# A change to a kernel

A Trainium2 kernel in raw Bass. Each change is traced through the code before it is run; then its result is given, and at the end why.

## The inputs

From the reference program:

~~~python
kernel_name = 'mk_dlrm_tower_d1_rec_r8_786a94'
~~~

The reference program's inputs, by name, type and shape:

~~~text
dense_ctx: float32 [2048, 16]
ids: int32 [2048, 27]
tbl_0: float32 [12500, 128]
tbl_1: float32 [12500, 128]
tbl_2: float32 [125000, 128]
tbl_3: float32 [12500, 128]
tbl_4: float32 [1000, 128]
tbl_5: float32 [1250, 128]
tbl_6: float32 [1250, 128]
tbl_7: float32 [12500, 128]
tbl_8: float32 [1250, 128]
tbl_9: float32 [12500, 128]
tbl_10: float32 [1250, 128]
tbl_11: float32 [1250, 128]
tbl_12: float32 [12500, 128]
tbl_13: float32 [1000, 128]
tbl_14: float32 [1250, 128]
tbl_15: float32 [12500, 128]
tbl_16: float32 [1250, 128]
tbl_17: float32 [12500, 128]
tbl_18: float32 [1000, 128]
tbl_19: float32 [1000, 128]
tbl_20: float32 [1250, 128]
tbl_21: float32 [1000, 128]
tbl_22: float32 [1000, 128]
tbl_23: float32 [1000, 128]
tbl_24: float32 [1250, 128]
tbl_25: float32 [1250, 128]
tbl_26: float32 [1250, 128]
W_top1: float32 [367, 512]
b_top1: float32 [512]
W_top2: float32 [512, 256]
b_top2: float32 [256]
W_top3: float32 [256, 1]
~~~

## The kernel

This version passes the check below.

~~~python
from contextlib import ExitStack
import concourse.bass as bass
from concourse import mybir
P = 128
F32 = mybir.dt.float32
F32R = mybir.dt.float32r
I32 = mybir.dt.int32
ONE_HOT = (4, 13, 18, 19, 20, 21, 22, 23)
ROWS_PER_CHUNK = 125
ALU = mybir.AluOpType
ACT = mybir.ActivationFunctionType
def dlrm_tower(nc, dense, ids, idsT, tables, w1, b1, w2, b2, w3, y):
    B, FEATS = ids.shape
    D = tables[0].shape[1]
    DENSE = dense.shape[1]
    H1, H2 = w2.shape
    FLAT = w1.shape[0]
    PAIRS = FEATS * (FEATS - 1) // 2
    assert D == P and FLAT == PAIRS + DENSE
    TILE = P
    TT = 4
    BLOCK = TILE * TT
    BLOCKS = B // BLOCK
    ROWS = 32
    J = P // ROWS
    G = BLOCK // J
    GT = TILE // J
    N = FEATS - 1
    PER_BANK = 4
    GATHERED = [f for f in range(FEATS) if f not in ONE_HOT]
    GF = len(GATHERED)
    QUADS = -(-GF // PER_BANK)
    HALF = BLOCK // 2
    HT = HALF // TILE
    O = len(ONE_HOT)
    R = ROWS_PER_CHUNK
    CHUNKS = [tables[f].shape[0] // R for f in ONE_HOT]
    MAXC = max(CHUNKS)
    GROUP = 2
    GROUPS = [c // GROUP for c in CHUNKS]
    GROUP_AT = [sum(GROUPS[:o]) for o in range(O + 1)]
    GH = GROUP_AT[O]
    SLOTS = 6
    ID_SLOTS = O // 2
    STEPS = O + HT * QUADS
    STAGES = 4
    assert all(tables[f].shape[0] == R * c and c % GROUP == 0 for f, c in zip(ONE_HOT, CHUNKS))
    assert 2 * GH % SLOTS == 0
    UNIT = 2 * PER_BANK
    UNITS = GT // UNIT
    ZB = -(-N // PER_BANK)
    KC = -(-FLAT // P)
    C1 = H1 // P
    C2 = H2 // P
    def quad(q):
        return GATHERED[q * PER_BANK:(q + 1) * PER_BANK]
    assert all(quad(q)[-1] - quad(q)[0] == len(quad(q)) - 1 for q in range(QUADS))
    quads = [(t, q) for t in range(HT) for q in range(QUADS)]
    plan = []
    for o in range(O):
        share = quads[len(quads) * o // O:len(quads) * (o + 1) // O]
        plan += [("quad", *tq) for tq in share] + [("one_hot", o)]
    last_plan = [step for step in plan if step[0] == "quad"]
    assert len(plan) == STEPS and STEPS % 2 == 0
    ctx = ExitStack()
    with ctx:
        def sb(name, shape, dt=F32):
            return ctx.enter_context(nc.sbuf_tensor(name, shape, dt))
        def ps(name, shape):
            return ctx.enter_context(nc.psum_tensor(name, shape, F32))
        def sem(name):
            return ctx.enter_context(nc.semaphore(name))
        idx = sb("idx", [P, TT, FEATS], I32)
        emb = sb("emb", [P, 2, GF, D])
        tbl_parts = sb("tbl_parts", [R, 2, sum(CHUNKS), D], F32R)
        ids_rows = sb("ids_rows", [R, ID_SLOTS, HALF], I32)
        one_hot = sb("one_hot", [R, SLOTS, GROUP, HALF], F32R)
        row_i = sb("row_i", [R, MAXC], I32)
        row_of = sb("row_of", [R, MAXC])
        embT = sb("embT", [P, TT, TILE, ROWS])
        gram = sb("gram", [P, N, G])
        flatT = sb("flatT", [P, KC, BLOCK])
        h1T = sb("h1T", [P, C1, BLOCK])
        y_sb = sb("y_sb", [1, BLOCK])
        w1_sb = sb("w1_sb", [P, KC, H1])
        w2_sb = sb("w2_sb", [P, C1, H2])
        w3_sb = sb("w3_sb", [P, C2])
        b1_sb = sb("b1_sb", [P, C1])
        b2_sb = sb("b2_sb", [P, C2])
        ident = sb("ident", [P, P])
        flat = h1T[:, :, :].rearrange("p c n -> p (c n)")[:, 0:J * FLAT].rearrange("p (j k) -> p j k", j=J)
        h2T = flatT
        embT_feats = embT[:, :, :, :].rearrange("p t c f -> p t f c")
        gram_flat = gram[0:R, :, :].rearrange("p n g -> p (n g)")
        stage = [gram_flat[:, 0:MAXC * D], gram_flat[:, MAXC * D:2 * MAXC * D],
                 h1T[0:R, :, :].rearrange("p c n -> p (c n)")[:, 0:MAXC * D],
                 flatT[0:R, :, :].rearrange("p c n -> p (c n)")[:, 0:MAXC * D]]
        part_at = [sum(CHUNKS[:o]) for o in range(O)]
        embT_ps = [ps(f"embT_ps{i}", [P, 512]) for i in range(2)]
        gram_ps = [ps(f"gram_ps{i}", [P, 2, 512]) for i in range(2)]
        late_ps = [ps(f"late_ps{i}", [P, 512]) for i in range(2)]
        ident_zeroed = sem("ident_zeroed")
        ident_ready = sem("ident_ready")
        pad_zeroed = sem("pad_zeroed")
        weights_loaded = sem("weights_loaded")
        idx_loaded = [sem(f"idx_loaded{t}") for t in range(TT)]
        gathered = [[sem(f"gathered{b}_{q}") for q in range(QUADS)] for b in range(2)]
        gather_allowed = sem("gather_allowed")
        turned = sem("turned")
        rows_numbered = sem("rows_numbered")
        row_of_ready = sem("row_of_ready")
        staged = [sem(f"staged{i}") for i in range(STAGES)]
        high_ready = sem("high_ready")
        low_ready = sem("low_ready")
        ids_loaded = [sem(f"ids_loaded{i}") for i in range(ID_SLOTS)]
        one_hot_built = sem("one_hot_built")
        one_hot_used = sem("one_hot_used")
        embT_ready = sem("embT_ready")
        dotted = sem("dotted")
        gram_ready = sem("gram_ready")
        z_turned = sem("z_turned")
        flat_ready = sem("flat_ready")
        dense_loaded = sem("dense_loaded")
        flat_turned = sem("flat_turned")
        flatT_ready = sem("flatT_ready")
        h1_summed = sem("h1_summed")
        h1_ready = sem("h1_ready")
        h2_summed = sem("h2_summed")
        h2_ready = sem("h2_ready")
        y_summed = sem("y_summed")
        y_ready = sem("y_ready")
        y_stored = sem("y_stored")
        block = ctx.enter_context(nc.Block())
        def each_block(eng, body):
            body(0)
            with eng.Fori(1, BLOCKS - 1) as s:
                body(s)
            body(BLOCKS - 1)
        def last(s):
            return isinstance(s, int) and s == BLOCKS - 1
        def steps(s, half):
            for at, step in enumerate(last_plan if last(s) and half == 1 else plan):
                yield step[0], step[1:], (O + half * STEPS + at) % 2, O + STEPS * (2 * s + half) + at
        def z_after(o):
            return range(min(ZB, 2 * o), min(ZB, 2 * o + 2))
        def following(s, half):
            return (s, 1) if half == 0 else (s + 1, 0)
        def first(s):
            return isinstance(s, int) and s == 0
        @block.sync
        def _(sp):
            def load_idx(s, t):
                if not first(s):
                    sp.wait_ge(turned, QUADS * (TT * (s - 1) + t + 1))
                sp.dma_start(idx[:, t, :], ids[bass.ds(s * BLOCK + t * TILE, TILE), :]).then_inc(idx_loaded[t], 16)
            def load_ids(s, half):
                for o, f in enumerate(ONE_HOT):
                    if not (first(s) and half == 0 and o < ID_SLOTS):
                        sp.wait_ge(one_hot_built, GH * (2 * s + half - (o < ID_SLOTS)) +
                                   GROUP_AT[(o - ID_SLOTS) % O + 1])
                    src = idsT[f:f + 1, bass.ds(s * BLOCK + half * HALF, HALF)].to_broadcast([R, HALF])
                    sp.dma_start(ids_rows[:, o % ID_SLOTS, :], src).then_inc(ids_loaded[o % ID_SLOTS], 16)
            def load_dense(s):
                sp.wait_ge(dotted, UNITS * TT * (s + 1))
                src = dense[bass.ds(s * BLOCK, BLOCK), :].rearrange("(g j) f -> g j f", j=J)
                sp.dma_start(flat[:, :, PAIRS:FLAT], src).then_inc(dense_loaded, 16)
            load_idx(0, 0)
            load_ids(0, 0)
            for t in range(1, TT):
                load_idx(0, t)
            for k in range(KC):
                rows = min(P, FLAT - k * P)
                sp.dma_start(w1_sb[0:rows, k, :], w1[k * P:k * P + rows, :]).then_inc(weights_loaded, 16)
            sp.dma_start(w2_sb[:, :, :], w2.rearrange("(k p) n -> p k n", p=P)).then_inc(weights_loaded, 16)
            sp.dma_start(w3_sb[:, :], w3).then_inc(weights_loaded, 16)
            sp.dma_start(b1_sb[:, :], b1).then_inc(weights_loaded, 16)
            sp.dma_start(b2_sb[:, :], b2).then_inc(weights_loaded, 16)
            load_ids(0, 1)
            with sp.Fori(1, BLOCKS) as s:
                for half in range(2):
                    for t in range(half * HT, (half + 1) * HT):
                        load_idx(s, t)
                    load_ids(s, half)
                    if half == 0:
                        load_dense(s - 1)
            load_dense(BLOCKS - 1)
        @block.gpsimd
        def _(pool):
            pool.memset(ident[:, :], 0.0).then_inc(ident_zeroed, 1)
            pool.wait_ge(ident_zeroed, 1)
            pool.affine_select(out=ident[:, :], in_=ident[:, :], compare_op=ALU.not_equal, fill=1.0, base=0,
                               pattern=[[-1, P]], channel_multiplier=1).then_inc(ident_ready, 1)
            pool.iota(row_i[:, :], pattern=[[R, MAXC]], base=0, channel_multiplier=1).then_inc(rows_numbered, 1)
            def gathers(s):
                for t in range(TT):
                    pool.wait_ge(idx_loaded[t], 16 * (s + 1))
                    for q in range(QUADS):
                        if not (first(s) and t < 2):
                            pool.wait_ge(turned, QUADS * (TT * s + t - 2) + q + 1)
                        pool.sem_inc(gather_allowed, 1)
                        for i, f in enumerate(quad(q)):
                            pool.indirect_dma_start(
                                emb[:, t % 2, q * PER_BANK + i, :], None, tables[f][:, :],
                                bass.IndirectOffsetOnAxis(ap=idx[:, t, f:f + 1], axis=0),
                            ).then_inc(gathered[t % 2][q], 16)
            each_block(pool, gathers)
        @block.tensor
        def _(pe):
            pe.wait_ge(ident_ready, 1)
            pe.wait_ge(pad_zeroed, TT)
            def bank_free(before):
                if not (isinstance(before, int) and before < 2):
                    pe.wait_ge(embT_ready, before - 1)
            def read_one_hot(s, half, o, bank, before):
                bank_free(before)
                if first(s) and half == 0:
                    pe.wait_ge(low_ready, o + 1)
                for i in range(GROUPS[o]):
                    k = GROUP_AT[o] + i
                    pe.wait_ge(one_hot_built, GH * (2 * s + half) + k + 1)
                    for c in range(GROUP):
                        chunk = i * GROUP + c
                        for part in range(2):
                            mm = pe.matmul(embT_ps[bank][:, 0:HALF], tbl_parts[:, part, part_at[o] + chunk, :],
                                           one_hot[:, (half * GH + k) % SLOTS, c, :],
                                           start=(chunk == 0 and part == 0),
                                           stop=(chunk == CHUNKS[o] - 1 and part == 1))
                    mm.then_inc(one_hot_used, 1)
            def turn(s, t, q, bank, before):
                pe.wait_ge(gathered[t % 2][q], 16 * len(quad(q)) * (2 * s + t // 2 + 1))
                bank_free(before)
                for i in range(len(quad(q))):
                    mm = pe.transpose(embT_ps[bank][:, i * P:(i + 1) * P], emb[:, t % 2, q * PER_BANK + i, :],
                                      ident[:, :])
                mm.then_inc(turned, 1)
            def dots(s, t):
                for u in range(UNITS):
                    if not (first(s) and t == 0 and u < 2):
                        pe.wait_ge(gram_ready, UNITS * (TT * s + t) + u - 1)
                    for i in range(UNIT):
                        c = (u * UNIT + i) * J
                        o = gram_ps[u % 2][:, i // PER_BANK, (i % PER_BANK) * J * N:(i % PER_BANK + 1) * J * N]
                        mm = pe.matmul(o, embT[:, t, c:c + J, :], embT[:, t, c:c + J, 1:FEATS],
                                         start=True, stop=True)
                    mm.then_inc(dotted, 1)
            def turn_dots(s, z):
                if z == 0:
                    pe.wait_ge(gram_ready, UNITS * TT * (s + 1))
                    if not first(s):
                        pe.wait_ge(y_ready, s)
                if z >= 2:
                    pe.wait_ge(flat_ready, ZB * s + z - 1)
                for i, n in enumerate(range(z * PER_BANK, min(N, (z + 1) * PER_BANK))):
                    mm = pe.transpose(late_ps[z % 2][:, i * P:(i + 1) * P], gram[:, n, :], ident[:, :])
                mm.then_inc(z_turned, 1)
            def turn_flat(s):
                pe.wait_ge(flat_ready, ZB * (s + 1))
                pe.wait_ge(dense_loaded, 16 * (s + 1))
                for k in range(KC):
                    rows = min(P, FLAT - k * P)
                    if k >= 2:
                        pe.wait_ge(flatT_ready, KC * s + k - 1)
                    for j in range(J):
                        mm = pe.transpose(late_ps[(ZB + k) % 2][0:rows, j * P:(j + 1) * P],
                                            flat[:, j, k * P:k * P + rows], ident[:, :])
                    mm.then_inc(flat_turned, 1)
            def layer1(s):
                pe.wait_ge(flatT_ready, KC * (s + 1))
                for c in range(C1):
                    if c >= 2:
                        pe.wait_ge(h1_ready, C1 * s + c - 1)
                    for k in range(KC):
                        rows = min(P, FLAT - k * P)
                        mm = pe.matmul(late_ps[(ZB + KC + c) % 2][:, :], w1_sb[0:rows, k, c * P:(c + 1) * P],
                                         flatT[0:rows, k, :], start=(k == 0), stop=(k == KC - 1))
                    mm.then_inc(h1_summed, 1)
            def layer2(s):
                pe.wait_ge(h1_ready, C1 * (s + 1))
                for c in range(C2):
                    for k in range(C1):
                        mm = pe.matmul(late_ps[(ZB + KC + C1 + c) % 2][:, :], w2_sb[:, k, c * P:(c + 1) * P],
                                         h1T[:, k, :], start=(k == 0), stop=(k == C1 - 1))
                    mm.then_inc(h2_summed, 1)
            def layer3(s):
                pe.wait_ge(h2_ready, C2 * (s + 1))
                for k in range(C2):
                    mm = pe.matmul(late_ps[(ZB + KC + C1 + C2) % 2][0:1, :], w3_sb[:, k:k + 1], h2T[:, k, :],
                                     start=(k == 0), stop=(k == C2 - 1))
                mm.then_inc(y_summed, 1)
            def body(s):
                for half in range(2):
                    for kind, what, bank, before in steps(s, half):
                        if kind == "quad":
                            turn(s, half * HT + what[0], what[1], bank, before)
                            continue
                        o = what[0]
                        read_one_hot(*following(s, half), o, bank, before)
                        if half == 0 and not first(s):
                            for z in z_after(o):
                                turn_dots(s - 1, z)
                            if o == O - 2:
                                turn_flat(s - 1)
                    behind = 0 if last(s) and half == 1 else 1
                    pe.wait_ge(embT_ready, before - behind + 1)
                    dots(s, half * HT)
                    if not first(s):
                        if half == 0:
                            layer1(s - 1)
                        else:
                            layer2(s - 1)
                    dots(s, half * HT + 1)
                    if half == 1 and not first(s):
                        layer3(s - 1)
                if first(s):
                    pe.wait_ge(weights_loaded, 16 * (KC + 4))
            for o in range(O):
                read_one_hot(0, 0, o, o % 2, o)
            each_block(pe, body)
            for z in range(ZB):
                turn_dots(BLOCKS - 1, z)
            turn_flat(BLOCKS - 1)
            layer1(BLOCKS - 1)
            layer2(BLOCKS - 1)
            layer3(BLOCKS - 1)
        @block.vector
        def _(dve):
            for t in range(TT):
                dve.memset(embT[:, t, :, FEATS:ROWS], 0.0).then_inc(pad_zeroed, 1)
            dve.wait_ge(rows_numbered, 1)
            dve.tensor_copy(row_of[:, :], row_i[:, :]).then_inc(row_of_ready, 1)
            dve.wait_ge(row_of_ready, 1)
            def split_low(o):
                at = slice(part_at[o], part_at[o] + CHUNKS[o])
                raw = stage[o % STAGES][:, 0:CHUNKS[o] * D].rearrange("p (c d) -> p c d", d=D)
                dve.wait_ge(high_ready, o + 1)
                dve.tensor_tensor(tbl_parts[:, 1, at, :], raw, tbl_parts[:, 0, at, :].bitcast(F32),
                                  ALU.subtract).then_inc(low_ready, 1)
            def build(s, half, o):
                dve.wait_ge(ids_loaded[o % ID_SLOTS], 16 * (2 * (2 * s + half) + o // ID_SLOTS + 1))
                for i in range(GROUPS[o]):
                    k = GROUP_AT[o] + i
                    if not (first(s) and half == 0 and k < SLOTS):
                        dve.wait_ge(one_hot_used, GH * (2 * s + half) + k - SLOTS + 1)
                    for c in range(GROUP):
                        chunk = i * GROUP + c
                        done = dve.tensor_scalar(one_hot[:, (half * GH + k) % SLOTS, c, :], ids_rows[:, o % ID_SLOTS, :],
                                                 row_of[:, chunk:chunk + 1], None, ALU.is_equal)
                    done.then_inc(one_hot_built, 1)
            def copy_dots(s, z):
                if z == 0 and not first(s):
                    dve.wait_ge(h2_summed, C2 * s)
                dve.wait_ge(z_turned, ZB * s + z + 1)
                for i, n in enumerate(range(z * PER_BANK + 1, min(N, (z + 1) * PER_BANK) + 1)):
                    at = n * (n - 1) // 2
                    done = dve.tensor_copy(
                        flat[:, :, at:at + n],
                        late_ps[z % 2][:, i * P:(i + 1) * P].rearrange("p (j m) -> p j m", j=J)[:, :, 0:n])
                done.then_inc(flat_ready, 1)
            def body(s):
                for half in range(2):
                    if last(s) and half == 1:
                        break
                    for o in range(O):
                        build(*following(s, half), o)
                        if half == 0 and not first(s) and o >= 1:
                            for z in z_after(o - 1):
                                copy_dots(s - 1, z)
            for o in range(O):
                split_low(o)
                build(0, 0, o)
            each_block(dve, body)
            for z in range(ZB):
                copy_dots(BLOCKS - 1, z)
        @block.scalar
        def _(act):
            SPLIT_AHEAD = 2
            def load_table(o):
                f = ONE_HOT[o]
                act.dma_start(stage[o % STAGES][:, 0:CHUNKS[o] * D].rearrange("p (c d) -> p c d", d=D),
                              tables[f].rearrange("(c p) d -> p c d", p=R)).then_inc(staged[o % STAGES], 16)
            def split_high(o):
                raw = stage[o % STAGES][:, 0:CHUNKS[o] * D].rearrange("p (c d) -> p c d", d=D)
                act.wait_ge(staged[o % STAGES], 16 * (o // STAGES + 1))
                act.copy(tbl_parts[:, 0, part_at[o]:part_at[o] + CHUNKS[o], :], raw).then_inc(high_ready, 1)
            def copy_one_hot(s, half, o, bank):
                act.wait_ge(one_hot_used, GH * (2 * s + half) + GROUP_AT[o + 1])
                act.copy(embT_feats[:, half * HT:(half + 1) * HT, ONE_HOT[o], :],
                         embT_ps[bank][:, 0:HALF].rearrange("p (t c) -> p t c", t=HT)).then_inc(embT_ready, 1)
            def copy_turned(s, t, q, bank):
                n = len(quad(q))
                act.wait_ge(turned, QUADS * (TT * s + t) + q + 1)
                act.copy(embT_feats[:, t, quad(q)[0]:quad(q)[0] + n, :],
                         embT_ps[bank][:, 0:n * P].rearrange("p (f c) -> p f c", f=n)).then_inc(embT_ready, 1)
            def copy_gram(s, t):
                if t == 0 and not first(s):
                    act.wait_ge(z_turned, ZB * s)
                for u in range(UNITS):
                    act.wait_ge(dotted, UNITS * (TT * s + t) + u + 1)
                    g = t * GT + u * UNIT
                    for j in range(J):
                        rows = slice(j * ROWS, (j + 1) * ROWS)
                        src = gram_ps[u % 2][rows, :, 0:PER_BANK * J * N].rearrange(
                            "p b (g j n) -> p b g j n", g=PER_BANK, j=J)[:, :, :, j, :]
                        dst = gram[rows, :, g:g + UNIT].rearrange("p n (b g) -> p b g n", b=2)
                        done = act.copy(dst, src)
                    done.then_inc(gram_ready, 1)
            def copy_flat(s):
                for k in range(KC):
                    rows = min(P, FLAT - k * P)
                    act.wait_ge(flat_turned, KC * s + k + 1)
                    act.copy(flatT[0:rows, k, :], late_ps[(ZB + k) % 2][0:rows, :]).then_inc(flatT_ready, 1)
            def relu1(s):
                for c in range(C1):
                    act.wait_ge(h1_summed, C1 * s + c + 1)
                    act.activation(h1T[:, c, :], late_ps[(ZB + KC + c) % 2][:, :], ACT.Relu,
                                   bias=b1_sb[:, c:c + 1]).then_inc(h1_ready, 1)
            def relu2(s):
                for c in range(C2):
                    act.wait_ge(h2_summed, C2 * s + c + 1)
                    act.activation(h2T[:, c, :], late_ps[(ZB + KC + C1 + c) % 2][:, :], ACT.Relu,
                                   bias=b2_sb[:, c:c + 1]).then_inc(h2_ready, 1)
            def store(s):
                act.wait_ge(y_summed, s + 1)
                if not first(s):
                    act.wait_ge(y_stored, 16 * s)
                act.copy(y_sb[0:1, :].rearrange("a (g j) -> a j g", j=J),
                         late_ps[(ZB + KC + C1 + C2) % 2][0:1, :].rearrange("a (j g) -> a j g", j=J),
                         ).then_inc(y_ready, 1)
                act.wait_ge(y_ready, s + 1)
                act.dma_start(y[bass.ds(s * BLOCK, BLOCK), :].rearrange("n a -> a n"),
                              y_sb[0:1, :]).then_inc(y_stored, 16)
            def body(s):
                for half in range(2):
                    if not (first(s) and half == 0):
                        act.wait_ge(dotted, UNITS * HT * (2 * s + half))
                    for kind, what, bank, _ in steps(s, half):
                        if kind == "quad":
                            copy_turned(s, half * HT + what[0], what[1], bank)
                            continue
                        copy_one_hot(*following(s, half), what[0], bank)
                        if half == 0 and not first(s) and what[0] == O - 2:
                            copy_flat(s - 1)
                    copy_gram(s, half * HT)
                    if not first(s):
                        if half == 0:
                            relu1(s - 1)
                        else:
                            relu2(s - 1)
                    copy_gram(s, half * HT + 1)
                    if half == 1 and not first(s):
                        store(s - 1)
                if first(s):
                    act.wait_ge(weights_loaded, 16 * (KC + 4))
            for o in range(STAGES):
                load_table(o)
            for o in range(SPLIT_AHEAD):
                split_high(o)
            for o in range(O):
                if o + SPLIT_AHEAD < O:
                    split_high(o + SPLIT_AHEAD)
                copy_one_hot(0, 0, o, o % 2)
                if o + STAGES < O:
                    load_table(o + STAGES)
            act.wait_ge(low_ready, O)
            each_block(act, body)
            copy_flat(BLOCKS - 1)
            relu1(BLOCKS - 1)
            relu2(BLOCKS - 1)
            store(BLOCKS - 1)
            act.wait_ge(y_stored, 16 * BLOCKS)
def kernel(**inputs):
    import numpy as np
    import concourse.bacc as bacc
    from concourse.bass_utils import run_bass_kernel_spmd
    arrays = {name: np.ascontiguousarray(a) for name, a in inputs.items()}
    for name in ("b_top1", "b_top2", "W_top3"):
        arrays[name] = np.ascontiguousarray(arrays[name].reshape(-1, P).T)
    arrays["idsT"] = np.ascontiguousarray(arrays["ids"].T)
    nc = bacc.Bacc("TRN2", target_bir_lowering=False, num_devices=1)
    ap = {name: nc.dram_tensor(f"in_{name}", a.shape, mybir.dt.from_np(a.dtype), kind="ExternalInput").ap()
          for name, a in arrays.items()}
    feats = arrays["ids"].shape[1]
    y = nc.dram_tensor("out_y", (arrays["ids"].shape[0], 1), F32, kind="ExternalOutput").ap()
    dlrm_tower(nc, ap["dense_ctx"], ap["ids"], ap["idsT"], [ap[f"tbl_{f}"] for f in range(feats)], ap["W_top1"], ap["b_top1"],
               ap["W_top2"], ap["b_top2"], ap["W_top3"], y)
    r = run_bass_kernel_spmd(nc, [{f"in_{name}": a for name, a in arrays.items()}], core_ids=[0])
    return r.results[0]["out_y"]
~~~

## The check

Each version is built for the chip and then run in the instruction-level simulator with its race detector on. The run must end, and the outputs must be finite and agree with the reference within bounds. A version can fail by a data race, a semaphore race, a deadlock, NaN or inf, wrong values, a read of memory that it has not written, or a refusal by the build. The simulator fills memory that was never written with NaN and refuses most reads of bytes that still belong to an earlier tile.

## Change 1, to the kernel above

~~~diff
--- before.py
+++ after.py
@@ -60,8 +60,12 @@
     for o in range(O):
         share = quads[len(quads) * o // O:len(quads) * (o + 1) // O]
         plan += [("quad", *tq) for tq in share] + [("one_hot", o)]
+    first_plan = [step for step in plan if step[0] == "one_hot"]
     last_plan = [step for step in plan if step[0] == "quad"]
-    assert len(plan) == STEPS and STEPS % 2 == 0
+    PREPARED = 3
+    assert len(plan) == STEPS and O % 2 == 0 and O > PREPARED
+    def place(step):
+        return ("one_hot", step[1] % 2) if step[0] == "one_hot" else ("quad", 0)
     ctx = ExitStack()
     with ctx:
         def sb(name, shape, dt=F32):
@@ -75,8 +79,8 @@
         tbl_parts = sb("tbl_parts", [R, 2, sum(CHUNKS), D], F32R)
         ids_rows = sb("ids_rows", [R, ID_SLOTS, HALF], I32)
         one_hot = sb("one_hot", [R, SLOTS, GROUP, HALF], F32R)
-        row_i = sb("row_i", [R, MAXC], I32)
-        row_of = sb("row_of", [R, MAXC])
+        row_i = sb("row_i", [R, 1], I32)
+        minus_row = sb("minus_row", [R, 1])
         embT = sb("embT", [P, TT, TILE, ROWS])
         gram = sb("gram", [P, N, G])
         flatT = sb("flatT", [P, KC, BLOCK])
@@ -96,7 +100,8 @@
                  h1T[0:R, :, :].rearrange("p c n -> p (c n)")[:, 0:MAXC * D],
                  flatT[0:R, :, :].rearrange("p c n -> p (c n)")[:, 0:MAXC * D]]
         part_at = [sum(CHUNKS[:o]) for o in range(O)]
-        embT_ps = [ps(f"embT_ps{i}", [P, 512]) for i in range(2)]
+        quad_ps = ps("quad_ps", [P, 512])
+        one_hot_ps = ps("one_hot_ps", [P, 2, HALF])
         gram_ps = [ps(f"gram_ps{i}", [P, 2, 512]) for i in range(2)]
         late_ps = [ps(f"late_ps{i}", [P, 512]) for i in range(2)]
         ident_zeroed = sem("ident_zeroed")
@@ -108,7 +113,8 @@
         gather_allowed = sem("gather_allowed")
         turned = sem("turned")
         rows_numbered = sem("rows_numbered")
-        row_of_ready = sem("row_of_ready")
+        minus_row_ready = sem("minus_row_ready")
+        ids_relative = sem("ids_relative")
         staged = [sem(f"staged{i}") for i in range(STAGES)]
         high_ready = sem("high_ready")
         low_ready = sem("low_ready")
@@ -139,8 +145,16 @@
         def last(s):
             return isinstance(s, int) and s == BLOCKS - 1
         def steps(s, half):
-            for at, step in enumerate(last_plan if last(s) and half == 1 else plan):
-                yield step[0], step[1:], (O + half * STEPS + at) % 2, O + STEPS * (2 * s + half) + at
+            mine = last_plan if last(s) and half == 1 else plan
+            history = (first_plan if first(s) and half == 0 else plan) + mine
+            behind = len(history) - len(mine)
+            for at, step in enumerate(mine):
+                same = [k for k in range(behind + at) if place(history[k]) == place(step)]
+                free = O + STEPS * (2 * s + half) + (same[-1] - behind) + 1 if same else None
+                yield step[0], step[1:], free
+        def copied(s, half):
+            mine = last_plan if last(s) and half == 1 else plan
+            return O + STEPS * (2 * s + half) + max(k for k, step in enumerate(mine) if step[0] == "quad") + 1
         def z_after(o):
             return range(min(ZB, 2 * o), min(ZB, 2 * o + 2))
         def following(s, half):
@@ -153,8 +167,9 @@
                 if not first(s):
                     sp.wait_ge(turned, QUADS * (TT * (s - 1) + t + 1))
                 sp.dma_start(idx[:, t, :], ids[bass.ds(s * BLOCK + t * TILE, TILE), :]).then_inc(idx_loaded[t], 16)
-            def load_ids(s, half):
-                for o, f in enumerate(ONE_HOT):
+            def load_ids(s, half, some):
+                for o in some:
+                    f = ONE_HOT[o]
                     if not (first(s) and half == 0 and o < ID_SLOTS):
                         sp.wait_ge(one_hot_built, GH * (2 * s + half - (o < ID_SLOTS)) +
                                    GROUP_AT[(o - ID_SLOTS) % O + 1])
@@ -165,9 +180,10 @@
                 src = dense[bass.ds(s * BLOCK, BLOCK), :].rearrange("(g j) f -> g j f", j=J)
                 sp.dma_start(flat[:, :, PAIRS:FLAT], src).then_inc(dense_loaded, 16)
             load_idx(0, 0)
-            load_ids(0, 0)
+            load_ids(0, 0, range(ID_SLOTS))
             for t in range(1, TT):
                 load_idx(0, t)
+            load_ids(0, 0, range(ID_SLOTS, O))
             for k in range(KC):
                 rows = min(P, FLAT - k * P)
                 sp.dma_start(w1_sb[0:rows, k, :], w1[k * P:k * P + rows, :]).then_inc(weights_loaded, 16)
@@ -175,14 +191,15 @@
             sp.dma_start(w3_sb[:, :], w3).then_inc(weights_loaded, 16)
             sp.dma_start(b1_sb[:, :], b1).then_inc(weights_loaded, 16)
             sp.dma_start(b2_sb[:, :], b2).then_inc(weights_loaded, 16)
-            load_ids(0, 1)
+            load_ids(0, 1, range(O))
             with sp.Fori(1, BLOCKS) as s:
                 for half in range(2):
+                    load_ids(s, half, range(PREPARED))
                     for t in range(half * HT, (half + 1) * HT):
                         load_idx(s, t)
-                    load_ids(s, half)
-                    if half == 0:
+                    if half == 1:
                         load_dense(s - 1)
+                    load_ids(s, half, range(PREPARED, O))
             load_dense(BLOCKS - 1)
         @block.gpsimd
         def _(pool):
@@ -190,7 +207,7 @@
             pool.wait_ge(ident_zeroed, 1)
             pool.affine_select(out=ident[:, :], in_=ident[:, :], compare_op=ALU.not_equal, fill=1.0, base=0,
                                pattern=[[-1, P]], channel_multiplier=1).then_inc(ident_ready, 1)
-            pool.iota(row_i[:, :], pattern=[[R, MAXC]], base=0, channel_multiplier=1).then_inc(rows_numbered, 1)
+            pool.iota(row_i[:, :], pattern=[[0, 1]], base=0, channel_multiplier=-1).then_inc(rows_numbered, 1)
             def gathers(s):
                 for t in range(TT):
                     pool.wait_ge(idx_loaded[t], 16 * (s + 1))
@@ -208,11 +225,11 @@
         def _(pe):
             pe.wait_ge(ident_ready, 1)
             pe.wait_ge(pad_zeroed, TT)
-            def bank_free(before):
-                if not (isinstance(before, int) and before < 2):
-                    pe.wait_ge(embT_ready, before - 1)
-            def read_one_hot(s, half, o, bank, before):
-                bank_free(before)
+            def wait_free(free):
+                if free is not None:
+                    pe.wait_ge(embT_ready, free)
+            def read_one_hot(s, half, o, free):
+                wait_free(free)
                 if first(s) and half == 0:
                     pe.wait_ge(low_ready, o + 1)
                 for i in range(GROUPS[o]):
@@ -221,17 +238,16 @@
                     for c in range(GROUP):
                         chunk = i * GROUP + c
                         for part in range(2):
-                            mm = pe.matmul(embT_ps[bank][:, 0:HALF], tbl_parts[:, part, part_at[o] + chunk, :],
+                            mm = pe.matmul(one_hot_ps[:, o % 2, :], tbl_parts[:, part, part_at[o] + chunk, :],
                                            one_hot[:, (half * GH + k) % SLOTS, c, :],
                                            start=(chunk == 0 and part == 0),
                                            stop=(chunk == CHUNKS[o] - 1 and part == 1))
                     mm.then_inc(one_hot_used, 1)
-            def turn(s, t, q, bank, before):
+            def turn(s, t, q, free):
                 pe.wait_ge(gathered[t % 2][q], 16 * len(quad(q)) * (2 * s + t // 2 + 1))
-                bank_free(before)
+                wait_free(free)
                 for i in range(len(quad(q))):
-                    mm = pe.transpose(embT_ps[bank][:, i * P:(i + 1) * P], emb[:, t % 2, q * PER_BANK + i, :],
-                                      ident[:, :])
+                    mm = pe.transpose(quad_ps[:, i * P:(i + 1) * P], emb[:, t % 2, q * PER_BANK + i, :], ident[:, :])
                 mm.then_inc(turned, 1)
             def dots(s, t):
                 for u in range(UNITS):
@@ -289,19 +305,18 @@
                 mm.then_inc(y_summed, 1)
             def body(s):
                 for half in range(2):
-                    for kind, what, bank, before in steps(s, half):
+                    for kind, what, free in steps(s, half):
                         if kind == "quad":
-                            turn(s, half * HT + what[0], what[1], bank, before)
+                            turn(s, half * HT + what[0], what[1], free)
                             continue
                         o = what[0]
-                        read_one_hot(*following(s, half), o, bank, before)
+                        read_one_hot(*following(s, half), o, free)
                         if half == 0 and not first(s):
                             for z in z_after(o):
                                 turn_dots(s - 1, z)
                             if o == O - 2:
                                 turn_flat(s - 1)
-                    behind = 0 if last(s) and half == 1 else 1
-                    pe.wait_ge(embT_ready, before - behind + 1)
+                    pe.wait_ge(embT_ready, copied(s, half))
                     dots(s, half * HT)
                     if not first(s):
                         if half == 0:
@@ -314,7 +329,7 @@
                 if first(s):
                     pe.wait_ge(weights_loaded, 16 * (KC + 4))
             for o in range(O):
-                read_one_hot(0, 0, o, o % 2, o)
+                read_one_hot(0, 0, o, o - 1 if o >= 2 else None)
             each_block(pe, body)
             for z in range(ZB):
                 turn_dots(BLOCKS - 1, z)
@@ -326,9 +341,6 @@
         def _(dve):
             for t in range(TT):
                 dve.memset(embT[:, t, :, FEATS:ROWS], 0.0).then_inc(pad_zeroed, 1)
-            dve.wait_ge(rows_numbered, 1)
-            dve.tensor_copy(row_of[:, :], row_i[:, :]).then_inc(row_of_ready, 1)
-            dve.wait_ge(row_of_ready, 1)
             def split_low(o):
                 at = slice(part_at[o], part_at[o] + CHUNKS[o])
                 raw = stage[o % STAGES][:, 0:CHUNKS[o] * D].rearrange("p (c d) -> p c d", d=D)
@@ -336,15 +348,16 @@
                 dve.tensor_tensor(tbl_parts[:, 1, at, :], raw, tbl_parts[:, 0, at, :].bitcast(F32),
                                   ALU.subtract).then_inc(low_ready, 1)
             def build(s, half, o):
-                dve.wait_ge(ids_loaded[o % ID_SLOTS], 16 * (2 * (2 * s + half) + o // ID_SLOTS + 1))
+                dve.wait_ge(ids_relative, O * (2 * s + half) + o + 1)
                 for i in range(GROUPS[o]):
                     k = GROUP_AT[o] + i
                     if not (first(s) and half == 0 and k < SLOTS):
                         dve.wait_ge(one_hot_used, GH * (2 * s + half) + k - SLOTS + 1)
                     for c in range(GROUP):
                         chunk = i * GROUP + c
-                        done = dve.tensor_scalar(one_hot[:, (half * GH + k) % SLOTS, c, :], ids_rows[:, o % ID_SLOTS, :],
-                                                 row_of[:, chunk:chunk + 1], None, ALU.is_equal)
+                        done = dve.tensor_scalar(one_hot[:, (half * GH + k) % SLOTS, c, :],
+                                                 ids_rows[:, o % ID_SLOTS, :].bitcast(F32),
+                                                 float(R * chunk), None, ALU.is_equal)
                     done.then_inc(one_hot_built, 1)
             def copy_dots(s, z):
                 if z == 0 and not first(s):
@@ -382,15 +395,24 @@
                 raw = stage[o % STAGES][:, 0:CHUNKS[o] * D].rearrange("p (c d) -> p c d", d=D)
                 act.wait_ge(staged[o % STAGES], 16 * (o // STAGES + 1))
                 act.copy(tbl_parts[:, 0, part_at[o]:part_at[o] + CHUNKS[o], :], raw).then_inc(high_ready, 1)
-            def copy_one_hot(s, half, o, bank):
+            def prepare(s, half, o):
+                act.wait_ge(ids_loaded[o % ID_SLOTS], 16 * (2 * (2 * s + half) + o // ID_SLOTS + 1))
+                ids_of = ids_rows[:, o % ID_SLOTS, :]
+                act.activation(ids_of.bitcast(F32), ids_of, ACT.Identity, bias=minus_row[:, :]).then_inc(ids_relative, 1)
+            def prepare_after(s, half, o):
+                if o + PREPARED < O:
+                    prepare(s, half, o + PREPARED)
+                elif not (last(s) and half == 1):
+                    prepare(*following(s, half), o + PREPARED - O)
+            def copy_one_hot(s, half, o):
                 act.wait_ge(one_hot_used, GH * (2 * s + half) + GROUP_AT[o + 1])
                 act.copy(embT_feats[:, half * HT:(half + 1) * HT, ONE_HOT[o], :],
-                         embT_ps[bank][:, 0:HALF].rearrange("p (t c) -> p t c", t=HT)).then_inc(embT_ready, 1)
-            def copy_turned(s, t, q, bank):
+                         one_hot_ps[:, o % 2, :].rearrange("p (t c) -> p t c", t=HT)).then_inc(embT_ready, 1)
+            def copy_turned(s, t, q):
                 n = len(quad(q))
                 act.wait_ge(turned, QUADS * (TT * s + t) + q + 1)
                 act.copy(embT_feats[:, t, quad(q)[0]:quad(q)[0] + n, :],
-                         embT_ps[bank][:, 0:n * P].rearrange("p (f c) -> p f c", f=n)).then_inc(embT_ready, 1)
+                         quad_ps[:, 0:n * P].rearrange("p (f c) -> p f c", f=n)).then_inc(embT_ready, 1)
             def copy_gram(s, t):
                 if t == 0 and not first(s):
                     act.wait_ge(z_turned, ZB * s)
@@ -433,11 +455,12 @@
                 for half in range(2):
                     if not (first(s) and half == 0):
                         act.wait_ge(dotted, UNITS * HT * (2 * s + half))
-                    for kind, what, bank, _ in steps(s, half):
+                    for kind, what, _ in steps(s, half):
                         if kind == "quad":
-                            copy_turned(s, half * HT + what[0], what[1], bank)
+                            copy_turned(s, half * HT + what[0], what[1])
                             continue
-                        copy_one_hot(*following(s, half), what[0], bank)
+                        copy_one_hot(*following(s, half), what[0])
+                        prepare_after(*following(s, half), what[0])
                         if half == 0 and not first(s) and what[0] == O - 2:
                             copy_flat(s - 1)
                     copy_gram(s, half * HT)
@@ -453,12 +476,18 @@
                     act.wait_ge(weights_loaded, 16 * (KC + 4))
             for o in range(STAGES):
                 load_table(o)
+            act.wait_ge(rows_numbered, 1)
+            act.copy(minus_row[:, :], row_i[:, :]).then_inc(minus_row_ready, 1)
+            act.wait_ge(minus_row_ready, 1)
+            for o in range(PREPARED):
+                prepare(0, 0, o)
             for o in range(SPLIT_AHEAD):
                 split_high(o)
             for o in range(O):
                 if o + SPLIT_AHEAD < O:
                     split_high(o + SPLIT_AHEAD)
-                copy_one_hot(0, 0, o, o % 2)
+                copy_one_hot(0, 0, o)
+                prepare_after(0, 0, o)
                 if o + STAGES < O:
                     load_table(o + STAGES)
             act.wait_ge(low_ready, O)
~~~

### Trace

1. The diff, hunk by hunk.
- Plan: adds `first_plan`, `PREPARED = 3` and `place(step)`; one-hot steps are placed by parity, quads in one place.
- SBUF: `row_i` becomes `[R, 1]`, and `row_of` is replaced by `minus_row [R, 1]`.
- PSUM: `embT_ps[0..1]` (two banks) become `quad_ps [P, 512]` and `one_hot_ps [P, 2, HALF]`.
- Semaphores: `row_of_ready` goes; `minus_row_ready` and `ids_relative` come.
- `steps` yields `free`; `copied` replaces the `before - behind + 1` count.
- Sync: `load_ids` takes a range and is split around `load_idx`; `load_dense(s - 1)` moves to half 1.
- GpSimd: iota with multiplier -1.
- PE: `wait_free`, the new destinations, and the `copied` wait.
- Vector: the row_of copy is removed; `build` waits on `ids_relative` and compares `ids_rows` as F32 with an immediate.
- Scalar: `prepare`, `prepare_after`, and a new prologue.

2. PSUM space. BLOCK = 512 and HALF = 256. `quad_ps` is 2 KiB, one bank. `one_hot_ps` is 2 x 256 x 4 = 2048 bytes, one bank holding both parities. `gram_ps` takes 4 banks and `late_ps` takes 2. The sum is 8 banks, so it fits.

3. Counts in `steps`. For s = 0, half 0, `history` is 8 one-hots plus `plan`, and `behind` = 8. The first quad has no predecessor, so it gets None. One-hot 0 in the plan follows prologue one-hot 6 in its place: free = 8 + (6 - 8) + 1 = 7, and the seventh copy is indeed o = 6. A quad at index k after a quad at k-1 waits for base + k. In a middle half the history is the prior `plan`, and a negative offset reaches back into that half's counts. In the last half the prior full plan precedes `last_plan`. In the prologue, `o - 1` for o = 2 is 1, the copy of o = 0. Each wait names exactly the previous reader of the same place.

4. `copied`. In a full plan the last quad is at STEPS - 2, giving base + STEPS - 1, equal to the old count. In `last_plan` it gives base + its length, also the old count. The half's one-hot features were copied in the preceding half, and the scalar queue increments `embT_ready` in that order, so `dots` reads finished data.

5. Arithmetic of the one-hot. iota gives -p. `prepare` writes id - p as F32 over the int32 bytes, with the same address and element size. The comparison with 125*chunk is true exactly when id = 125*chunk + p, with p in 0..124, and these small integers are exact. `minus_row` is written by `act.copy`, and `act.wait_ge(minus_row_ready, 1)` precedes its use as bias. The bias is an SBUF `[R, 1]` operand, which is legal. Immediates on Vector are fp32, also legal.

6. Is `ids_rows` reused too early? The load of o + 4 waits for `one_hot_built` of o. That build waited for `ids_relative >= O*(2s+half)+o+1`, which the in-place activation raises. DMA, activation, build and next DMA form a chain. No two loads of one slot are in flight together, so `ids_loaded` keeps single meaning at each 16.

7. Can `prepare` deadlock? Prologue: prepare 0..2 need only the first loads. Prepare 3 follows copy 0, and its load has no wait. Prepare 4 follows copy 1, and its load needs built 0, which is complete. At o = 5, prepare of the following half's 0 needs built 4, already used. On Sync, s = 1, half 0: `load_ids` 0..2 come before `load_idx(1, 0..1)`, whose waits are turned >= QUADS and 2*QUADS, met in body(0) half 0. Ids 3..7 are wanted in body(0) half 1. In half 1, ids 0..2 precede `load_idx(1, 2..3)` and `load_dense(0)`, which needs all dots of block 0. Ids 3..7 of (1, 1) are first wanted in body(1) half 0, after those dots. In the last block, `not (last(s) and half == 1)` stops preparing a half that does not exist. No cycle appears.

8. `load_dense` writes `flat`, which aliases `h1T`. Its wait for dotted of block s-1 lies after `layer2(s-2)` on PE, so the old reads are finished. `turn_flat(s-1)` waits for `dense_loaded`, and Sync reaches that load without needing the `turn_flat`. This move holds.

9. Do the two slots of `one_hot_ps` stay apart in time? PE writes `one_hot_ps[:, o % 2, :]`; Scalar reads the same slot after `one_hot_used`. Prologue, o = 0: PE's last matmul raises `one_hot_used`, and Scalar reads columns 0..255. PE goes on to o = 1 with `free` None, waiting only for `low_ready >= 2` and `one_hot_built`, and writes columns 256..511. Neither wait concerns the copy of 0. At o = 2 the wait is `embT_ready >= 1`, so the copy of o = 1 may run while PE writes slot 0. A middle trip behaves alike, since `place` keys on parity: quads may lie between two one-hots, but they wait only for the previous quad copy.

10. Both slots lie in one 2 KiB bank and span all 128 partitions, hence the same quadrants. The Trainium skill (PSUM page) says a TensorE write and a ScalarE read of one bank and quadrant at once are a collision even at disjoint columns, with wrong data read. The old code used separate banks for alternate steps, so its overlap was safe. The change loses that separation with no wait in its place.

11. Does `start=True` add damage? It clears the bank's written bits, not data. Groups run one after another on PE, so slot 0's sum is complete before slot 1's start, and no partial sum is lost. But that start touches bits of the whole bank while Scalar may be reading it, which again is unordered.

12. `quad_ps`: PE waits for the previous quad copy before writing, and one-hot traffic is in another bank. This place is closed by `wait_free(free)`.

13. Weighing. Counts, values, space and progress all hold. The unordered pair is PE's matmuls of one-hot o+1 against Scalar's copy of o in the single bank of `one_hot_ps`, first possible at o = 0 of the prologue. Overlap depends on timing, yet no wait excludes it anywhere. The forecast is a PSUM bank conflict; the remaining doubt is whether the overlap is caught for disjoint columns.

Verdict before the run: it fails with a data race (chance of passing: 34 in 100).

### Result

The version failed with a data race.

~~~text
PsumBankConflict: PSUM bank conflict (core 0): Activation READ(one_hot_ps) and the earlier PE WRITE(one_hot_ps) both use PSUM bank 1, partitions 0-31, and nothing orders them: the earlier instruction is PE instruction #28 and engine Activation is only synchronized with PE instructions through #16.
Prior Instruction I-1223 :  PE Matmult out=[dt.float32@one_hot_ps_set+256:[[512, 128], [1, 256]]] in=[dt.float32r@one_hot_set+256:[[3072, 125], [1, 256]], dt.float32r@tbl_parts_set+10112:[[16896, 125], [1, 128]]] start_tensor_calc=False stop_tensor_calc=False tile_size=(128, 128) tile_position=(0, 0)  update:S[one_hot_used]++1
Current Instruction I-4536 : ACT TensorCopy wait:S[one_hot_used]>=4 out=[dt.float32@embT_set+4:[[16384, 128], [32, 256]]] in=[dt.float32@one_hot_ps_set:[[512, 128], [1, 256]]]  update:S[embT_ready]++1
~~~

## Trying a fix

Steps 9 and 10 found this. The prior PE write at `one_hot_ps_set+256` is prologue one-hot 1; the Activation read at offset 0 is the copy of one-hot 0. Its `one_hot_used` wait of 4 orders it only through PE #16, while the write is #28. All eight banks are taken, so a wait must supply the order.

~~~diff
--- before.py
+++ after.py
@@ -66,5 +66,5 @@
     assert len(plan) == STEPS and O % 2 == 0 and O > PREPARED
     def place(step):
-        return ("one_hot", step[1] % 2) if step[0] == "one_hot" else ("quad", 0)
+        return step[0]
     ctx = ExitStack()
     with ctx:
@@ -330,5 +330,5 @@
                     pe.wait_ge(weights_loaded, 16 * (KC + 4))
             for o in range(O):
-                read_one_hot(0, 0, o, o - 1 if o >= 2 else None)
+                read_one_hot(0, 0, o, o if o >= 1 else None)
             each_block(pe, body)
             for z in range(ZB):
~~~

Each one-hot now waits for the copy of the one before it: prologue count o, then the last one-hot place in `history`. PE and Scalar therefore never share the `one_hot_ps` bank at once, while quads keep their own bank. The new risk is a cycle, but Scalar's work before each awaited copy needs only earlier PE steps, and `turn_flat` still precedes `copy_flat`. A fault in the reordered loads or in `prepare` could still have been hidden; their recount shows none. Chance of passing: 88 in 100.

The patched version passed the check.

The patched version passed, so the check finds the bank's accesses ordered and no hang; it was not run on a chip. The patch cures the fault with the order one shared bank needs, and gives up the overlap of one one-hot's matmuls with the previous one's copy. The cause's "so a wait must supply the order" is too strong: reworking `gram_ps`, which holds four banks, could free one for the second slot.

## Why change 1 failed

The deciding rule is on the Trainium skill's PSUM page: a TensorE write and a ScalarE read of one bank and quadrant at once collide, even at disjoint columns. Before the change, the two `embT_ps` banks took alternate steps, and each step waited for the copy made two steps earlier. A chip would be harmed whenever the two accesses overlap: the page measured error 1004 and wrong data.

The trace in hindsight. Steps 9 and 10 decided it: the missing wait at o = 1, then the one bank shared by both slots. The pair is the one named in step 13.

One clause is false: step 13 says of the overlap that "no wait excludes it anywhere", and step 9's "behaves alike" is too wide in the same way. Between one-hot 7 of a half and the next half's one-hot 0, `dots` waits at u = 2 for a `gram_ready` that Scalar raises after its copy of one-hot 7. Where two quads lie between two one-hots, the second quad waits for the first quad's copy, which Scalar makes after the earlier one-hot's copy. Those pairs are ordered; the prologue pair is not, so the forecast stands.

The open doubt in step 13, "whether the overlap is caught for disjoint columns", is settled: the checker reports it by bank and partitions. The patched version leaves the quad waits, the loads and `prepare` of steps 5 to 8 as they were, and it passed. Its one-hot waits replace those that step 3 counted: those named the previous reader of the same columns correctly, but the bank needed the previous reader of either slot. Step 11's point about `start=True` names no separate fault: the same waits now hold back that start until the copy has ended.

To carry over. When a change packs two alternating PSUM buffers into one tensor, add up the bytes per bank and check that each TensorE write is ordered, before or after, against every other engine's access to that bank and quadrant, not only to its own columns.
